# A change to a kernel

A Trainium2 kernel in raw Bass. Each change is traced through the code before it is run; then its result is given, and at the end why.

## The inputs

From the reference program:

~~~python
kernel_name = 'mk_adaln_d1_jaxref_r4_ba4b26'
_drawn_inputs = setup_inputs
def setup_inputs(seed: int=0):
    np.random.seed(seed)
    _w = jnp.asarray
    def _L0_attn_setup():
        import jax, jax.numpy as jnp
        import numpy as np
        NUM_HEADS = 16
        key = jax.random.key(seed)
        k1, k2, k3, k4 = jax.random.split(key, 4)
        B, N, D = (4, 512, 256)
        inputs = jax.random.normal(k1, (B, N, D), dtype=jnp.float32)
        w_in = jax.random.normal(k2, (3 * D, D), dtype=jnp.float32) * D ** (-0.5)
        w_out = jax.random.normal(k3, (D, D), dtype=jnp.float32) * D ** (-0.5)
        b_out = jax.random.normal(k4, (D,), dtype=jnp.float32) * 0.02
        return {'inputs': inputs, 'w_in': w_in, 'w_out': w_out, 'b_out': b_out}
    _L0_attn_in = _L0_attn_setup()
    def _L0_ffn_setup():
        import jax, jax.numpy as jnp
        import numpy as np
        DIM = 256
        def _reference_tuple_inner(x, W_r, W_k, W_v, mu_r, mu_k):
            B, T, C = x.shape
            x_prev = jnp.concatenate([jnp.zeros((B, 1, C), x.dtype), x[:, :-1, :]], axis=1)
            xr = mu_r * x + (1.0 - mu_r) * x_prev
            xk = mu_k * x + (1.0 - mu_k) * x_prev
            r = jax.nn.sigmoid(jnp.einsum('btc,dc->btd', xr, W_r))
            k = jnp.einsum('btc,dc->btd', xk, W_k)
            k_act = jnp.square(jax.nn.relu(k))
            out = r * jnp.einsum('btc,dc->btd', k_act, W_v)
            new_state = x[:, -1, :]
            return (out, new_state)
        key = jax.random.key(seed)
        ks = jax.random.split(key, 6)
        B, T, C = (8, 512, DIM)
        x = jax.random.normal(ks[0], (B, T, C), dtype=jnp.float32)
        s = 1.0 / np.sqrt(C)
        W_r = jax.random.uniform(ks[1], (C, C), jnp.float32, -s, s)
        W_k = jax.random.uniform(ks[2], (C, C), jnp.float32, -s, s)
        W_v = jax.random.uniform(ks[3], (C, C), jnp.float32, -s, s)
        mu_r = jax.random.uniform(ks[4], (C,), jnp.float32)
        mu_k = jax.random.uniform(ks[5], (C,), jnp.float32)
        return {'x': x, 'W_r': W_r, 'W_k': W_k, 'W_v': W_v, 'mu_r': mu_r, 'mu_k': mu_k}
    _L0_ffn_in = _L0_ffn_setup()
    _L0_c = _w((lambda *s: np.random.randn(*s).astype(np.float32) * 0.05)(8, 256))
    _L0_wmod = _w((lambda *s: np.random.randn(*s).astype(np.float32) * 0.05)(256, 6 * 256) * 256 ** (-0.5))
    _d = {'L0_attn_inputs': _L0_attn_in['inputs'], 'L0_attn_w_in': _L0_attn_in['w_in'], 'L0_attn_w_out': _L0_attn_in['w_out'], 'L0_attn_b_out': _L0_attn_in['b_out'], 'L0_ffn_W_r': _L0_ffn_in['W_r'], 'L0_ffn_W_k': _L0_ffn_in['W_k'], 'L0_ffn_W_v': _L0_ffn_in['W_v'], 'L0_ffn_mu_r': _L0_ffn_in['mu_r'], 'L0_ffn_mu_k': _L0_ffn_in['mu_k'], 'L0_c': _L0_c, 'L0_wmod': _L0_wmod}
    _x0 = _d['L0_attn_inputs']
    _d['L0_attn_inputs'] = jax.random.normal(jax.random.fold_in(jax.random.key(seed), 1), (8, 1024, 256), dtype=_x0.dtype)
    del _x0
    return _d
def setup_inputs(seed=0):
    import zlib
    import numpy as np
    out = dict(_drawn_inputs(seed))
    spreads = {}
    factors = {'L0_attn_b_out': 25.454,
     'L0_ffn_W_r': 8.0,
     'L0_ffn_W_k': 3.02,
     'L0_ffn_W_v': 2.769,
     'L0_ffn_mu_r': 8.0,
     'L0_ffn_mu_k': 5.006}
    for name, (base, spread) in spreads.items():
        noise = np.random.default_rng([zlib.crc32(name.encode()), seed]).standard_normal(out[name].shape)
        drawn = base * np.exp(spread * noise) if base else spread * noise
        out[name] = jnp.asarray(drawn.astype(out[name].dtype))
    for name, factor in factors.items():
        out[name] = (out[name] * factor).astype(out[name].dtype)
    return out
~~~

## The kernel

This version passes the check below. Parts that the changes do not touch are left out, as marked.

~~~python
from contextlib import ExitStack
import concourse.bass as bass
from concourse import mybir
F32 = mybir.dt.float32
F32R = mybir.dt.float32r
BF16 = mybir.dt.bfloat16
I32 = mybir.dt.int32
ALU = mybir.AluOpType
ACT = mybir.ActivationFunctionType
AX_X = mybir.AxisListType.X
P = 128
B, N, D, H = 8, 1024, 256, 16
HD = D // H
KC = D // P
NT = N // P
G = 4
HALF = 512
QT = 256
STEPS = 12
EPS = 1e-5
SCALE = float(HD) ** -0.5
MASKED = -3.0e38
Q_PARTS = (0, 0, 0, 1, 1, 2)
K_PARTS = (0, 1, 2, 0, 1, 0)
ROWS = len(Q_PARTS) * HD
MROWS = 3
FILL = 2 * len(Q_PARTS) * 16
COL_STEPS = [(P * j, HALF, j) for j in range(4)] + [(max(HALF, P * j), N, j) for j in range(NT)]
DIAGONAL = [t for t, (q0, _, j) in enumerate(COL_STEPS) if q0 == P * j]
COL_HEADS = [{1: 4, 2: 2, 3: 1, 4: 1}[(q1 - q0) // P] for q0, q1, _ in COL_STEPS]
COL_FIRST = [sum(G // n for n in COL_HEADS[:t]) for t in range(STEPS + 1)]
COLS = COL_FIRST[STEPS]
MT0_AFTER = 3
def row_units():
    units = []
    for i in range(NT):
        spans = [(0, P * (i + 1))] if i < 4 else [(0, HALF), (HALF, P * (i + 1))]
        for second, (k0, k1) in enumerate(spans):
            width = k1 - k0
            heads = min(G, HALF // width)
            heads = 1 if heads == 3 else heads
            units += [(i, range(h, h + heads), k0, k1, second) for h in range(0, G, heads)]
    return units
ROW_UNITS = row_units()
FIRST_HALF = sum(1 for u in ROW_UNITS if u[0] < 4)
MT0 = FIRST_HALF + MT0_AFTER
ORDER = ROW_UNITS[:MT0] + ["mt0"] + ROW_UNITS[MT0:]
MT1 = len(ORDER)
UNITS = MT1 + 1
PER_STEP = [3, 3, 3, 3, 4, 4, 4, 4, 4, 3, 3, 1]
assert sum(PER_STEP) == len(ORDER)
V_STEPS, QK_STEPS, T_STEPS = (0, 1, 2, 3), (4, 6, 7, 8), (4, 6, 8, 10)
BACK_UNITS = ("out", "norm", "recept", "key", "value")
BACK_STEPS = dict(zip(BACK_UNITS, (2, 5, 9, 10, 13)))
BACK_END = 15
TAIL_LAG = 5
W_QK, W_V, W_O, W_R, W_K, W_F = 0, 1024, 1536, 2048, 2560, 3072
W_ALL = 3584
def build(nc, x, w_in_t, w_out_t, b_out, w_r_t, w_k_t, w_v_t, mu_r, mu_k, c_t, wmod, out):
    x_tiles = x.rearrange("b (t p) c -> b p t c", p=P)
    out_tiles = out.rearrange("b (t p) c -> b p t c", p=P)
    def wait(eng, sem, value):
        if not (isinstance(value, int) and value <= 0):
            eng.wait_ge(sem, value)
    with ExitStack() as ctx:
        def sb(name, shape, dt=F32):
            return ctx.enter_context(nc.sbuf_tensor(name, shape, dt))
        def ps(name, shape, dt=F32):
            return ctx.enter_context(nc.psum_tensor(name, shape, dt))
        def sem(name):
            return ctx.enter_context(nc.semaphore(name))
        passed = {name: sem(f"passed_{name}") for name in ("sp", "pool", "dve")}
        def wait_apart(eng, name, semaphore, value):
            if not (isinstance(value, int) and value <= 0):
                eng.wait_ge(semaphore, value)
                eng.sem_inc(passed[name], 1)
# ... lines 77 to 141 left out
        gate_rows = nc.dram_tensor("gate_rows", (B, 3 * D), F32, kind="Internal").ap()
        recip_rows = [nc.dram_tensor(f"recip_rows{i}", (H, HALF), F32, kind="Internal").ap() for i in range(2)]
# ... lines 144 to 222 left out
        def attends(kind):
            return kind in ("start", "second", "mid", "last")
        def fronts(kind):
            return kind in ("first", "start", "second", "mid")
        def backs(kind):
            return kind in ("second", "mid", "last", "drain")
        def has_rows(kind, s):
            return fronts(kind) if s == G - 1 else attends(kind)
        def has_late(kind, s):
            return backs(kind) if s == 0 else attends(kind)
        def pipeline(eng, body):
            body(-1, "first")
            body(0, "start")
            body(1, "second")
            with eng.Fori(2, B - 1) as b:
                body(b, "mid")
            body(B - 1, "last")
            body(B, "drain")
        def timeline(b, kind):
            if kind == "drain":
                for t in range((G - 1) * TAIL_LAG + BACK_END):
                    at = [(b - 1, G - 1, t + STEPS)] + [(b, s, t - TAIL_LAG * s) for s in range(G)]
                    yield 0, t, [(bb, s, u) for bb, s, u in at if 0 <= u < BACK_END]
                return
            for s in range(G):
                for t in range(STEPS):
                    at = []
                    if s > 0 and backs(kind):
                        at.append((b, s - 1, t + STEPS))
                    if s == 0 and kind in ("mid", "last"):
                        at.append((b - 1, G - 1, t + STEPS))
                    if backs(kind):
                        at.append((b, s, t))
                    yield s, t, [(bb, ss, u) for bb, ss, u in at if u < BACK_END]
        def exp_index(b, s, c):
            return b * (COLS * G) + (COLS * s + c)
        def bank_of(position, period):
            if position >= 3:
                return position % 3, 3
            last = max(p for p in range(period) if p % 3 == position)
            return position, position + period - last
        def val_index(b, s, t):
            return b * (STEPS * G) + (STEPS * s + t)
        def unit_index(b, s, u):
            return b * (UNITS * G) + (UNITS * (s + 1) + u)
        def quarters(b, s):
            return b * G + (s - G)
        def front_unit(b, kind, s, t):
            if s == 0 and attends(kind):
                if t in V_STEPS:
                    k = V_STEPS.index(t)
                    return "v", k, b * 4 + (k + 1)
                if t in QK_STEPS:
                    k = QK_STEPS.index(t)
                    return "qk", 4 + k, b * 8 + (4 + k + 1)
            if s == 1 and fronts(kind) and t in T_STEPS:
                k = T_STEPS.index(t)
                return "transposed", k, b * 4 + (4 + k + 1)
            if s == 2 and fronts(kind) and t in QK_STEPS:
                k = QK_STEPS.index(t)
                return "qk", k, b * 8 + (8 + k + 1)
            return None
        def back_unit(bb, s, u):
            for name, step in BACK_STEPS.items():
                if u == step:
                    return name, quarters(bb, s) + 1
            return None
        def dense_units(b, kind):
            units = []
            for s, t, at in timeline(b, kind):
                f = front_unit(b, kind, s, t)
                if f:
                    units.append((s, t, f[0], f[2]))
                for item in at:
                    u = back_unit(*item)
                    if u:
                        units.append((s, t, *u))
            return units
        BEFORE = {"start": "first", "second": "start", "mid": "second", "last": "mid", "drain": "last"}
        def gaps(t):
            first, n = sum(PER_STEP[:t]), PER_STEP[t]
            out = [[] for _ in range(5)]
            for k in range(n):
                out[k * 5 // n].append(first + k)
            return out
        def residual(bb, s):
            return xq_tail[s] if isinstance(bb, int) and bb == B else xq[s % 2][:]
        block = ctx.enter_context(nc.Block())
        @block.sync
        def _(sp):
# ... lines 313 to 328 left out
            def hold(semaphore, value):
                wait_apart(sp, "sp", semaphore, value)
            def fill_stacks(b, s, half, sides):
                buf = s % 2
                hold(cols_ready, exp_index(b, s - 2, COLS if half else COL_FIRST[8]))
                hold(parts_done, b * 8 + (8 * (s // 4) + 4 * (s % 4 // 2) + 2 * (half + 1)))
                lo = 64 * (s % 2)
                cols = slice(HALF * half, HALF * (half + 1))
                for side in sides:
                    stack, parts, which = ((q_stack, q_parts, Q_PARTS), (k_stack, k_parts, K_PARTS))[side]
                    for r, part in enumerate(which):
                        sp.dma_start(stack[buf][HD * r:HD * (r + 1), :, cols],
                                     parts[part][lo:lo + 64, cols]).then_inc(stack_filled[buf][half], 16)
            def place_values(b, s, half):
                hold(val_copied, b * (2 * G) + (2 * s + half + 1))
                cols = slice(HALF * half, HALF * (half + 1))
                sp.dma_start(att[64 * (s % 2):64 * (s % 2) + 64, s // 2, cols],
                             val_out[half][0:P:2, :]).then_inc(att_placed[half], 16)
                sp.dma_start(sums[half][32 * s:32 * s + 32, :],
                             val_out[half][1:P:32, :]).then_inc(att_placed[half], 16)
# ... lines 349 to 359 left out
            def load_residual(b, s):
                if isinstance(b, int) and b == B:
                    hold(val_done, val_index(b, 0, 0) - 1)
                    sp.dma_start(xq_tail[s], x_tiles[b - 1, :, 2 * s:2 * s + 2, :]).then_inc(xq_tail_in[s], 16)
                else:
                    hold(out_stored[s % 2], (b * 2 + (s // 2 - 2)) * 16)
                    sp.dma_start(xq[s % 2][:], x_tiles[bass.ds(b - 1, 1), :, 2 * s:2 * s + 2, :]
                                 ).then_inc(xq_in[s % 2], 16)
            def load_gates(b):
                hold(x1_done, quarters(b, 0))
                sp.dma_start(gates_att[:].rearrange("p a n -> p (a n)"),
                             gate_rows[bass.ds(b - 1, 1), 0:2 * D].partition_broadcast(P)).then_inc(gates_att_in, 16)
            def load_mix_gate(b):
                hold(out_done, quarters(b, 0))
                sp.dma_start(gates_mix[:], gate_rows[bass.ds(b - 1, 1), 2 * D:3 * D].partition_broadcast(P)
                             ).then_inc(gates_mix_in, 16)
            def body(b, kind):
                for s in range(1 if kind == "drain" else G):
                    if has_rows(kind, s):
                        fill_stacks(b, s + 1, 1, (0,))
                    if backs(kind) and s == 0:
                        load_gates(b)
                    if backs(kind):
                        for quarter in range(G) if kind == "drain" else [s]:
                            load_residual(b, quarter)
                    if has_late(kind, s):
                        if s == 1:
                            hold(att_done, b * 2)
                        if s == 0:
                            place_values(b - 1, G - 1, 1)
                        else:
                            place_values(b, s - 1, 1)
                    if has_rows(kind, s) and not attends(kind):
                        fill_stacks(b, s + 1, 1, (1,))
                    if fronts(kind) and s == (1 if kind == "first" else 0):
                        hold(xn_a_done, b * 4 + 4)
                        sp.dma_start(xa[:], x_tiles[bass.ds(b + 1, 1)]).then_inc(xa_in, 16)
                    if attends(kind):
                        hold(max_done, unit_index(b, s - 1, MT1) + 1)
                        for part in range(3):
                            sp.dma_start(q_stack[s % 2][ROWS + part:ROWS + part + 1, :, HALF:N],
                                         max_rows[1][G * part:G * part + G, :]).then_inc(max_placed[1], 16)
                        if has_rows(kind, s):
                            fill_stacks(b, s + 1, 1, (1,))
                    if backs(kind) and s == 0:
                        load_mix_gate(b)
                        spread_recips(b - 1, 1)
                    if attends(kind):
                        if s == 0:
                            hold(att_done, b * 2 - 1)
                        place_values(b, s, 0)
                    if has_rows(kind, s):
                        hold(max_done, unit_index(b, s, MT0) + 1)
                        for part in range(3):
                            sp.dma_start(q_stack[(s + 1) % 2][ROWS + part:ROWS + part + 1, :, 0:HALF],
                                         max_rows[0][G * part:G * part + G, :]).then_inc(max_placed[0], 16)
                    if fronts(kind) if s >= 2 else attends(kind):
                        fill_stacks(b, s + 2, 0, (0, 1))
                    if attends(kind) and s == G - 1:
                        spread_recips(b, 0)
# ... lines 420 to 424 left out
        def _(pool):
# ... lines 426 to 439 left out
            def rstd(var, mv, out_t, mv_done, var_done, rstd_done, count):
                wait_apart(pool, "pool", mv_done, count)
                nc.gpsimd.tensor_scalar(var[:], mv[:, :, 1], EPS, None, ALU.add).then_inc(var_done, 1)
                pool.wait_ge(var_done, count)
                nc.gpsimd.tensor_tensor(out_t[:], var[:], neg_half[:], ALU.pow).then_inc(rstd_done, 1)
            def select(b, s, t):
                wait_apart(pool, "pool", exp_done, exp_index(b, s, COL_FIRST[t + 1]))
                w = weights[:, t % 2, :, 0:P]
                nc.gpsimd.affine_select(out=w, in_=w, compare_op=ALU.is_ge, fill=0.0, base=0,
                                        pattern=[[0, G], [1, P]], channel_multiplier=-1).then_inc(sel_done, 1)
            def front(b, kind, s, t):
                unit = front_unit(b, kind, s, t - 1)
                if unit and unit[0] == "qk":
                    _, k, count = unit
                    side = (q_parts, k_parts)[k % 2]
                    cols = slice(HALF * (k % 4 // 2), HALF * (k % 4 // 2 + 1))
                    wait_apart(pool, "pool", free["qk"], count)
                    nc.gpsimd.tensor_copy(side[1][:, cols], qk_rest[:]).then_inc(part2_done, 1)
                    pool.wait_ge(part2_done, count)
                    nc.gpsimd.tensor_tensor(side[2][:, cols], qk_rest[:], side[1][:, cols],
                                            ALU.subtract).then_inc(parts_done, 1)
                if unit and unit[0] == "transposed":
                    _, k, count = unit
                    cols = slice(QT * k, QT * (k + 1))
                    pool.wait_ge(free["transposed"], count)
                    nc.gpsimd.tensor_tensor(h_lo[:, :, cols], h_full[:], h_hi[:, :, cols].bitcast(F32),
                                            ALU.subtract).then_inc(h_lo_done, 1)
                if s == 1 and fronts(kind) and t + 2 in T_STEPS:
                    k = T_STEPS.index(t + 2)
                    rstd(var_a, mv_a, rstd_a, mv_a_done, var_a_done, rstd_a_done, b * 4 + (4 + k + 1))
            def back(b, s, u):
                q = quarters(b, s)
                tail = isinstance(b, int) and b == B
                xr = residual(b, s)
                if u == 1:
                    if tail:
                        pool.wait_ge(xq_tail_in[s], 16)
                    else:
                        pool.wait_ge(xq_in[s % 2], (b * 2 + (s // 2 - 1)) * 16)
                    if s == 0:
                        pool.wait_ge(gates_att_in, b * 16)
                    gb = gates_att[:, 1:2, :].broadcast_to([P, 2, D])
                    nc.gpsimd.tensor_tensor(xr, xr, gb, ALU.add).then_inc(xb_done, 1)
                    pool.wait_ge(o_hi_done, q + 1)
                    nc.gpsimd.tensor_tensor(o_lo[:], att_n[:, :, QT * s:QT * (s + 1)], o_hi[:].bitcast(F32),
                                            ALU.subtract).then_inc(o_lo_done, 1)
                if u == 4:
                    rstd(var_c, mv_c, rstd_c, mv_c_done, var_c_done, rstd_c_done, q + 1)
                if u == 6:
                    now, before = h2[s % 2], h2[1 - s % 2]
                    wait_apart(pool, "pool", mixed_done, q * 2)
                    if s == 0:
                        nc.gpsimd.memset(now[:, :, 0:1], 0.0).then_inc(prev_col_done, 1)
                    else:
                        nc.gpsimd.tensor_copy(now[:, :, 0:1], before[:, :, QT:QT + 1]).then_inc(prev_col_done, 1)
                    pool.wait_ge(prev_col_done, q + 1)
                    pool.wait_ge(free["norm"], q + 1)
                    nc.gpsimd.tensor_tensor(h2_diff[:], now[:, :, 1:1 + QT], now[:, :, 0:QT],
                                            ALU.subtract).then_inc(diff_done, 1)
                if u == 8:
                    wait(pool, ready["key"], q)
                    for m in range(2):
                        pool.wait_ge(mix_hi_done, q * 2 + (m + 1))
                        nc.gpsimd.tensor_tensor(mix_lo[:, m], mixed[:, m], mix_hi[:, m].bitcast(F32),
                                                ALU.subtract).then_inc(mix_lo_done, 1)
                if u == 11:
                    pool.wait_ge(k_hi_done, q + 1)
                    nc.gpsimd.tensor_tensor(k_lo[:], k_sq[:], k_hi[:].bitcast(F32), ALU.subtract
                                            ).then_inc(k_lo_done, 1)
                if u == 14:
                    if s == 0:
                        pool.wait_ge(gates_mix_in, b * 16)
                    pool.wait_ge(free["value"], q + 1)
                    gh = gates_mix[:].rearrange("p (a n) -> p a n", a=1).broadcast_to([P, 2, D])
                    nc.gpsimd.tensor_tensor(mix_out[:], mix_out[:], gh, ALU.mult).then_inc(scaled_done, 1)
                    pool.wait_ge(scaled_done, q + 1)
                    nc.gpsimd.tensor_tensor(xr, xr, mix_out[:], ALU.add).then_inc(out_done, 1)
                    pool.wait_ge(out_done, q + 1)
                    nc.gpsimd.dma_start(out_tiles[bass.ds(b - 1, 1), :, 2 * s:2 * s + 2, :], xr
                                        ).then_inc(out_stored_tail if tail else out_stored[s % 2], 16)
            def body(b, kind):
                for s, t, at in timeline(b, kind):
                    if attends(kind) and t in DIAGONAL:
                        select(b, s, t)
                    front(b, kind, s, t)
                    for item in at:
                        back(*item)
            pipeline(nc.gpsimd, body)
        @block.scalar
        def _(act):
            act.wait_ge(w_loaded, 96)
            nc.scalar.activation(w_hi[:], w_raw, ACT.Copy).then_inc(w_hi_done, 1)
            act.wait_ge(small_loaded, 80)
            nc.scalar.activation(c_tanh, c_sb, ACT.Tanh, scale=0.5).then_inc(tanh_done, 1)
            act.wait_ge(setup_done, 3)
            def exps(b, s, t, c):
                q0, q1, _ = COL_STEPS[t]
                n = COL_HEADS[t]
                h = (c - COL_FIRST[t]) * n
                act.wait_ge(cols_ready, exp_index(b, s, c) + 1)
                if h == 0:
                    wait(act, val_done, val_index(b, s, t) - 1)
                bank, _ = bank_of(COLS * s + c, COLS * G)
                nc.scalar.activation(weights[:, t % 2, h:h + n, 0:q1 - q0],
                                     col_ps[bank][:, 0:n * (q1 - q0)].rearrange("p (h q) -> p h q", h=n),
                                     ACT.Exp, scale=SCALE).then_inc(exp_done, 1)
            def copy_values(b, s, half):
                act.wait_ge(val_done, val_index(b, s, 12 if half else 4))
                wait(act, att_placed[half], (b * G + s) * 32)
                nc.scalar.activation(val_out[half][:], val_ps[:], ACT.Copy).then_inc(val_copied, 1)
            def front(b, kind, s, t):
                unit = front_unit(b, kind, s, t)
                if not unit:
                    return
                name, k, count = unit
                act.wait_ge(ready[name], count)
                if name == "v":
                    if k == 0:
                        wait(act, val_done, val_index(b, 0, 0))
                    nc.scalar.activation(v_ones[:, 2 * k:2 * k + 2, :, :, 0],
                                         dense_ps[:].rearrange("p a (h d) -> p a h d", h=H), ACT.Copy
                                         ).then_inc(free["v"], 1)
                if name == "qk":
                    if k % 4 == 0:
                        for i in range(2):
                            for half in range(2):
                                wait(act, stack_filled[i][half], (b * 2 + (1 if s == 0 else 2)) * FILL)
                    side, half = (q_parts, k_parts)[k % 2], k % 4 // 2
                    nc.scalar.activation(side[0][:, HALF * half:HALF * (half + 1)], dense_flat, ACT.Copy
                                         ).then_inc(part1_done, 1)
                if name == "transposed":
                    if k == 0:
                        act.wait_ge(mod_a_done, b + 2)
                    wait(act, h_lo_done, count - 1)
                    for c in range(KC):
                        nc.scalar.activation(h_full[:, c, :], dense_ps[:, c, :], ACT.Identity,
                                             bias=mod_front[:, c:c + 1], scale=mod_front[:, 2 + c:3 + c])
                    for c in range(KC):
                        last = nc.scalar.activation(h_hi[:, c, QT * k:QT * (k + 1)], dense_ps[:, c, :],
                                                    ACT.Identity, bias=mod_front[:, c:c + 1],
                                                    scale=mod_front[:, 2 + c:3 + c])
                    last.then_inc(free["transposed"], 1)
            def back(b, s, u):
                q = quarters(b, s)
                if u == 1:
                    act.wait_ge(att_done, b * 2 - (1 if s < 2 else 0))
                    wait(act, ready["out"], q)
                    nc.scalar.activation(o_hi[:], att_n[:, :, QT * s:QT * (s + 1)], ACT.Copy).then_inc(o_hi_done, 1)
                if u == 6:
                    act.wait_ge(ready["norm"], q + 1)
                    if s == 0:
                        act.wait_ge(mod_c_done, b)
                    for c in range(KC):
                        last = nc.scalar.activation(h2[s % 2][:, c, 1:1 + QT], dense_ps[:, c, :], ACT.Identity,
                                                    bias=mod_back[:, c:c + 1], scale=mod_back[:, 2 + c:3 + c])
                    last.then_inc(free["norm"], 1)
                if u == 8:
                    wait(act, ready["key"], q)
                    for m in range(2):
                        act.wait_ge(mixed_done, q * 2 + (m + 1))
                        nc.scalar.activation(mix_hi[:, m], mixed[:, m], ACT.Copy).then_inc(mix_hi_done, 1)
                if u == 10:
                    act.wait_ge(ready["recept"], q + 1)
                    wait(act, free["value"], q)
                    nc.scalar.activation(recept[:], dense_ps[:], ACT.Tanh, scale=0.5).then_inc(free["recept"], 1)
                if u == 11:
                    act.wait_ge(ready["key"], q + 1)
                    nc.scalar.activation(k_relu[:], dense_ps[:], ACT.Relu).then_inc(free["key"], 1)
                    act.wait_ge(free["key"], q + 1)
                    wait(act, ready["value"], q)
                    nc.scalar.activation(k_sq[:], k_relu[:], ACT.Square)
                    nc.scalar.activation(k_hi[:], k_relu[:], ACT.Square).then_inc(k_hi_done, 1)
            def body(b, kind):
                for s, t, at in timeline(b, kind):
                    units = range(COL_FIRST[t], COL_FIRST[t + 1]) if attends(kind) else ()
                    for c in units[:len(units) // 2]:
                        exps(b, s, t, c)
                    for item in at:
                        back(*item)
                    for c in units[len(units) // 2:]:
                        exps(b, s, t, c)
                    if t == 0 and has_late(kind, s):
                        copy_values(*((b - 1, G - 1) if s == 0 else (b, s - 1)), 1)
                    if t == 4 and attends(kind):
                        copy_values(b, s, 0)
                    front(b, kind, s, t)
            pipeline(nc.scalar, body)
        @block.vector
        def _(dve):
            for i in range(2):
                nc.vector.memset(k_stack[i][ROWS:ROWS + MROWS, :, :], 1.0)
            dve.wait_ge(w_hi_done, 1)
            nc.vector.tensor_tensor(w_lo[:], w_raw, w_hi[:].bitcast(F32), ALU.subtract).then_inc(setup_done, 1)
            dve.wait_ge(tanh_done, 1)
            nc.vector.scalar_tensor_tensor(c_silu, c_tanh, 1.0, c_sb, ALU.add, ALU.mult).then_inc(setup_chain, 1)
            dve.wait_ge(setup_chain, 1)
            nc.vector.tensor_scalar(c_silu, c_silu, 0.5, None, ALU.mult).then_inc(silu_done, 1)
            dve.wait_ge(mod_ready, 1)
            mods = mod_t[:].rearrange("p (b i) -> p b i", i=8)
            nc.vector.tensor_copy(mods, col_ps[0][:, 0:8 * B].rearrange("p (i b) -> p b i", b=B)
                                  ).then_inc(setup_chain, 1)
            dve.wait_ge(setup_chain, 2)
            for i in (2, 6):
                last = nc.vector.tensor_scalar(mods[:, :, i:i + 2], mods[:, :, i:i + 2], 1.0, None, ALU.add)
            last.then_inc(setup_done, 1)
            gate_in = dense_flat[0:B, :]
            nc.vector.tensor_copy(gate_val, gate_in).then_inc(setup_chain, 1)
            dve.wait_ge(setup_chain, 3)
            nc.vector.tensor_scalar(gate_abs, gate_val, -1.0, None, ALU.mult).then_inc(setup_chain, 1)
            nc.vector.tensor_scalar(gate_sgn, gate_val, 0.0, 2.0, ALU.is_ge, ALU.mult).then_inc(setup_chain, 1)
            dve.wait_ge(setup_chain, 5)
            nc.vector.tensor_tensor(gate_abs, gate_abs, gate_val, ALU.max).then_inc(setup_chain, 1)
            dve.wait_ge(setup_chain, 6)
            nc.vector.tensor_scalar(gate_abs, gate_abs, 0.25, None, ALU.max).then_inc(setup_chain, 1)
            nc.vector.tensor_scalar(gate_sgn, gate_sgn, -1.0, None, ALU.add).then_inc(setup_chain, 1)
            dve.wait_ge(setup_chain, 8)
            nc.vector.tensor_tensor(gate_val, gate_abs, gate_sgn, ALU.mult).then_inc(setup_chain, 1)
            dve.wait_ge(setup_chain, 9)
            dve.wait_ge(small_loaded, 80)
            nc.vector.tensor_copy(gate_out[:, 0, :], gate_val[:, 0:D])
            nc.vector.tensor_tensor(gate_out[:, 1, :], gate_val[:, 0:D], b_rows, ALU.mult)
            nc.vector.tensor_scalar(gate_out[:, 2, :], gate_val[:, D:2 * D], 0.5, None, ALU.mult
                                    ).then_inc(gates_done, 1)
            dve.wait_ge(gate_stored, 16)
            nc.vector.memset(zero_col[:], 0.0).then_inc(setup_done, 1)
            dve.wait_ge(setup_done, 3)
            def maximum(b, s, u):
                at = unit_index(b, s, u)
                bank = row_ps[bank_of(UNITS * ((s + 1) % G) + u, UNITS * G)[0]]
                dve.wait_ge(rows_ready, at + 1)
                if u == MT1 or ORDER[u] == "mt0":
                    half = int(u == MT1)
                    wait(dve, max_placed[half], (b * G + (s + 1)) * 48)
                    nc.vector.tensor_copy(max_rows[half][:], bank[:].bitcast(BF16)[0:3 * G, 0:HALF]
                                          ).then_inc(max_done, 1)
                    return
                i, heads, k0, k1, second = ORDER[u]
                dest = (max_b[:, i - 4] if second else max_a[:, i])[:, heads[0]:heads[-1] + 1]
                nc.vector.reduce_max(dest, bank[:, 0:len(heads) * (k1 - k0)].rearrange(
                    "p (h k) -> p h k", h=len(heads)), AX_X).then_inc(max_done, 1)
                if u == FIRST_HALF - 1:
                    split_max(b, s, 0, at + 1)
                if u == MT1 - 1:
                    split_max(b, s, 1, at + 1)
            def split_max(b, s, half, upto):
                chain = b * (7 * G) + (7 * (s + 1) + 3 * half)
                dve.wait_ge(max_done, upto)
                src = max_a[:, 4 * half:4 * half + 4]
                parts = max_parts[half]
                if half:
                    nc.vector.tensor_tensor(src, src, max_b[:], ALU.max).then_inc(max_chain, 1)
                    chain = chain + 1
                    dve.wait_ge(max_chain, chain)
                nc.vector.tensor_scalar(parts[:, :, 0:G], src, -1.0, None, ALU.mult).then_inc(max_chain, 1)
                dve.wait_ge(max_chain, chain + 1)
                nc.vector.scalar_tensor_tensor(max_rest[:], src, -1.0, parts[:, :, 0:G], ALU.mult,
                                               ALU.subtract).then_inc(max_chain, 1)
                dve.wait_ge(max_chain, chain + 2)
                nc.vector.tensor_copy(parts[:, :, G:2 * G], max_rest[:]).then_inc(max_chain, 1)
                dve.wait_ge(max_chain, chain + 3)
                nc.vector.tensor_tensor(parts[:, :, 2 * G:3 * G], max_rest[:], parts[:, :, G:2 * G],
                                        ALU.subtract).then_inc(max_split, 1)
            def layernorm_stats(src, stats, mv, stats_done, mv_done, count):
                for i in range(2):
                    last = nc.vector.bn_stats(stats[:, i, :], src[:, i, :])
                last.then_inc(stats_done, 1)
                wait_apart(dve, "dve", stats_done, count)
                for i in range(2):
                    last = nc.vector.bn_aggr(mv[:, i, :], stats[:, i, :])
                last.then_inc(mv_done, 1)
            def layernorm_apply(src, mv, rstd, dst, rstd_done, done, count):
                dve.wait_ge(rstd_done, count)
                for i in range(2):
                    last = nc.vector.tensor_scalar(dst[:, i, :], src[:, i, :], mv[:, i, 0:1], rstd[:, i:i + 1],
                                                   ALU.subtract, ALU.mult)
                last.then_inc(done, 1)
            def front(b, kind, s, t):
                if not (s == 1 and fronts(kind)):
                    return
                if t == 0:
                    nc.vector.tensor_copy(mod_front[:], mod_t[:, bass.ds(b * 8 + 8, 4)]).then_inc(mod_a_done, 1)
                if t + 1 in T_STEPS:
                    k = T_STEPS.index(t + 1)
                    wait(dve, ready["transposed"], b * 4 + (4 + k))
                    layernorm_apply(xa[:, 2 * k:2 * k + 2, :], mv_a, rstd_a, xn_a, rstd_a_done, xn_a_done,
                                    b * 4 + (4 + k + 1))
                if t + 2 in T_STEPS:
                    k = T_STEPS.index(t + 2)
                    if k == 0:
                        dve.wait_ge(xa_in, b * 16 + 32)
                    layernorm_stats(xa[:, 2 * k:2 * k + 2, :], stats_a, mv_a, stats_a_done, mv_a_done,
                                    b * 4 + (4 + k + 1))
            def rest_of_qk(b, kind, s, t):
                unit = front_unit(b, kind, s, t)
                if unit and unit[0] == "qk":
                    _, k, count = unit
                    side, half = (q_parts, k_parts)[k % 2], k % 4 // 2
                    dve.wait_ge(part1_done, count)
                    wait(dve, parts_done, count - 1)
                    nc.vector.tensor_tensor(qk_rest[:], dense_flat,
                                            side[0][:, HALF * half:HALF * (half + 1)],
                                            ALU.subtract).then_inc(free["qk"], 1)
            def reciprocals(b, half):
                dve.wait_ge(att_placed[half], b * (32 * G) + 32 * G)
                nc.vector.reciprocal(sums[half][:], sums[half][:]).then_inc(recip_done, 1)
            def back(b, s, u):
                q = quarters(b, s)
                xr = residual(b, s)
                if u == 0 and s < 2:
                    dve.wait_ge(recip_in[s], b * 32)
                    wait(dve, o_lo_done, quarters(b, 0) - (2 if s == 0 else 0))
                    cols = slice(HALF * s, HALF * (s + 1))
                    nc.vector.tensor_tensor(att_n[:, :, cols], att[:, :, cols], recips[:], ALU.mult
                                            ).then_inc(att_done, 1)
                if u == 0 and s == 0:
                    nc.vector.tensor_copy(mod_back[:], mod_t[:, bass.ds(b * 8 - 4, 4)]).then_inc(mod_c_done, 1)
                if u == 3:
                    dve.wait_ge(ready["out"], q + 1)
                    ga = gates_att[:, 0:1, :].broadcast_to([P, 2, D])
                    nc.vector.tensor_tensor(gated[:], dense_ps[:], ga, ALU.mult).then_inc(free["out"], 1)
                    dve.wait_ge(free["out"], q + 1)
                    dve.wait_ge(xb_done, q + 1)
                    nc.vector.tensor_tensor(xr, xr, gated[:], ALU.add).then_inc(x1_done, 1)
                if u == 4:
                    dve.wait_ge(x1_done, q + 1)
                    layernorm_stats(xr, stats_c, mv_c, stats_c_done, mv_c_done, q + 1)
                if u == 5:
                    wait(dve, ready["norm"], q)
                    layernorm_apply(xr, mv_c, rstd_c, xn_c, rstd_c_done, xn_c_done, q + 1)
                if u == 7:
                    dve.wait_ge(diff_done, q + 1)
                    wait(dve, mix_lo_done, q * 2)
                    for m in range(2):
                        for c in range(KC):
                            last = nc.vector.scalar_tensor_tensor(
                                mixed[:, m, c, :], h2_diff[:, c, :], mus[:, m, c:c + 1],
                                h2[s % 2][:, c, 0:QT], ALU.mult, ALU.add)
                        last.then_inc(mixed_done, 1)
                if u == 14:
                    dve.wait_ge(ready["value"], q + 1)
                    wait(dve, out_done, q)
                    nc.vector.scalar_tensor_tensor(mix_out[:], recept[:], 1.0, dense_ps[:], ALU.add, ALU.mult
                                                   ).then_inc(free["value"], 1)
            def body(b, kind):
                for s, t, at in timeline(b, kind):
                    units = gaps(t) if has_rows(kind, s) else [[]] * 5
                    if t == 0 and attends(kind):
                        maximum(b, s - 1, MT1)
                    for u in units[0]:
                        maximum(b, s, u)
                    for item in at:
                        back(*item)
                    front(b, kind, s, t)
                    for u in units[1] + units[2] + units[3]:
                        maximum(b, s, u)
                    rest_of_qk(b, kind, s, t)
                    for u in units[4]:
                        maximum(b, s, u)
                    if t == 8 and s == G - 1 and attends(kind):
                        reciprocals(b, 0)
                    if t == 4 and s == 0 and backs(kind):
                        reciprocals(b - 1, 1)
            pipeline(nc.vector, body)
        @block.tensor
        def _(pe):
            pe.wait_ge(silu_done, 1)
            silu = c_silu.rearrange("p (k b) -> p k b", k=KC)
            for i, col in enumerate((0, P, D, D + P, 3 * D, 3 * D + P, 4 * D, 4 * D + P)):
                for c in range(KC):
                    nc.tensor.matmul(col_ps[0][:, B * i:B * (i + 1)], wmod_sb[:, c, col:col + P], silu[:, c, :],
                                     start=(c == 0), stop=(c == KC - 1))
            for i, col in enumerate((2 * D, 5 * D)):
                for c in range(KC):
                    last = nc.tensor.matmul(dense_ps[0:B, i, :], silu[:, c, :], wmod_sb[:, c, col:col + D],
                                            start=(c == 0), stop=(c == KC - 1))
            last.then_inc(mod_ready, 1)
            pe.wait_ge(consts_done, 1)
            pe.wait_ge(setup_done, 3)
            def score_columns(b, s, t, c):
                q0, q1, j = COL_STEPS[t]
                n = COL_HEADS[t]
                if c in (0, COL_FIRST[4]):
                    pe.wait_ge(max_placed[t // 4], b * (48 * G) + 48 * (s + 1))
                bank, ago = bank_of(COLS * s + c, COLS * G)
                wait(pe, exp_done, exp_index(b, s, c) + (1 - ago))
                for i in range(n):
                    h = (c - COL_FIRST[t]) * n + i
                    last = nc.tensor.matmul(col_ps[bank][:, i * (q1 - q0):(i + 1) * (q1 - q0)],
                                            k_stack[s % 2][:, h, P * j:P * (j + 1)],
                                            q_stack[s % 2][:, h, q0:q1], start=(i == 0), stop=(i == n - 1),
                                            skip_group_check=True)
                last.then_inc(cols_ready, 1)
            def row_unit(b, s, u):
                at = unit_index(b, s, u)
                number, ago = bank_of(UNITS * ((s + 1) % G) + u, UNITS * G)
                bank = row_ps[number]
                if u in (0, FIRST_HALF):
                    pe.wait_ge(stack_filled[(s + 1) % 2][int(u > 0)], (b * 2 + ((s + 1) // 2 + 1)) * FILL)
                wait(pe, max_done, at + (1 - ago))
                if u == MT1 or ORDER[u] == "mt0":
                    half = int(u == MT1)
                    pe.wait_ge(max_split, b * (2 * G) + (2 * (s + 1) + half + 1))
                    for i in range(4):
                        last = nc.tensor.transpose(bank[:].bitcast(BF16)[0:3 * G, P * i:P * (i + 1)],
                                                   max_parts[half][:, i, :], ident_bf[:])
                    last.then_inc(rows_ready, 1)
                    return
                i, heads, k0, k1, _ = ORDER[u]
                width = k1 - k0
                stack = (s + 1) % 2
                diagonal = k1 == P * (i + 1)
                for n, h in enumerate(heads):
                    end = n == len(heads) - 1
                    last = nc.tensor.matmul(bank[:, n * width:(n + 1) * width],
                                            q_stack[stack][0:ROWS, h, P * i:P * (i + 1)],
                                            k_stack[stack][0:ROWS, h, k0:k1],
                                            start=(n == 0), stop=(end and not diagonal), skip_group_check=True)
                    if diagonal:
                        last = nc.tensor.matmul(bank[:, (n + 1) * width - P:(n + 1) * width], ident_bf[:],
                                                causal[:], start=False, stop=end, skip_group_check=True)
                last.then_inc(rows_ready, 1)
            def values(b, s, t):
                q0, q1, j = COL_STEPS[t]
                base = 0 if t < 4 else HALF
                if t in DIAGONAL:
                    pe.wait_ge(sel_done, b * (8 * G) + (8 * s + DIAGONAL.index(t) + 1))
                else:
                    pe.wait_ge(exp_done, exp_index(b, s, COL_FIRST[t + 1]))
                if t in (0, 4):
                    wait(pe, val_copied, b * (2 * G) + (2 * s + t // 4))
                if s == 0 and t in (0, 2, 8):
                    pe.wait_ge(free["v"], b * 4 + {0: 1, 2: 2, 8: 4}[t])
                for h in range(G):
                    last = nc.tensor.matmul(val_ps[32 * h:32 * h + 32, q0 - base:q1 - base],
                                            v_ones[:, j, G * s + h].rearrange("p d a -> p (d a)"),
                                            weights[:, t % 2, h, 0:q1 - q0],
                                            start=(j == 0), stop=(q0 == P * j and q1 == q0 + P),
                                            skip_group_check=True)
                last.then_inc(val_done, 1)
            def product(dst, a_hi, a_lo, b_hi, b_lo):
                for c in range(KC):
                    nc.tensor.matmul(dst, a_hi(c), b_hi(c), start=(c == 0), stop=False)
                    nc.tensor.matmul(dst, a_hi(c), b_lo(c), start=False, stop=False)
                    last = nc.tensor.matmul(dst, a_lo(c), b_hi(c), start=False, stop=(c == KC - 1))
                return last
            def w(part, at, n, lo=0, hi=None):
                return lambda c: part[:, at + c * n + lo:at + c * n + (n if hi is None else hi)]
            def qk_unit(chunk, k):
                side, half = k % 2, k // 2
                at = D * side + P * chunk
                cols = slice(HALF * half, HALF * (half + 1))
                return product(dense_flat, w(w_hi, W_QK, 512, at, at + P), w(w_lo, W_QK, 512, at, at + P),
                               lambda c: h_hi[:, c, cols], lambda c: h_lo[:, c, cols])
            def transposes(src):
                for i in range(2):
                    for c in range(KC):
                        last = nc.tensor.transpose(dense_ps[:, c, P * i:P * (i + 1)], src[:, i, P * c:P * (c + 1)],
                                                   ident[:])
                return last
            def tokens_times(a_hi, a_lo, at):
                for i in range(2):
                    cols = slice(P * i, P * (i + 1))
                    last = product(dense_ps[:, i, :], lambda c: a_hi[:, c, cols], lambda c: a_lo[:, c, cols],
                                   w(w_hi, at, D), w(w_lo, at, D))
                return last
            def front(unit):
                name, k, count = unit
                if name == "v":
                    for i in range(2):
                        cols = slice(P * (2 * k + i), P * (2 * k + i + 1))
                        last = product(dense_ps[:, i, :], lambda c: h_hi[:, c, cols], lambda c: h_lo[:, c, cols],
                                       w(w_hi, W_V, D), w(w_lo, W_V, D))
                if name == "qk":
                    if k == 0:
                        pe.wait_ge(h_lo_done, (count - 1) // 2 + 4)
                    last = qk_unit(k // 4, k % 4)
                if name == "transposed":
                    pe.wait_ge(xn_a_done, count)
                    last = transposes(xn_a)
                last.then_inc(ready[name], 1)
            def back(b, s, u):
                unit = back_unit(b, s, u)
                if not unit:
                    return
                name, count = unit
                if name == "out":
                    pe.wait_ge(o_lo_done, count)
                    last = tokens_times(o_hi[:], o_lo[:], W_O)
                if name == "norm":
                    pe.wait_ge(xn_c_done, count)
                    last = transposes(xn_c)
                if name == "recept":
                    pe.wait_ge(mix_lo_done, count * 2 - 1)
                    last = tokens_times(mix_hi[:, 0], mix_lo[:, 0], W_R)
                if name == "key":
                    pe.wait_ge(mix_lo_done, count * 2)
                    for m in range(KC):
                        last = product(dense_ps[:, m, :], w(w_hi, W_K, D, P * m, P * (m + 1)),
                                       w(w_lo, W_K, D, P * m, P * (m + 1)),
                                       lambda c: mix_hi[:, 1, c, :], lambda c: mix_lo[:, 1, c, :])
                if name == "value":
                    pe.wait_ge(k_lo_done, count)
                    last = tokens_times(k_hi[:], k_lo[:], W_F)
                last.then_inc(ready[name], 1)
            def body(b, kind):
                dense = dense_units(b, kind)
                before = [None] if kind == "first" else [dense_units(b - 1, BEFORE[kind])[-1]]
                def claim_dense():
                    if before[0]:
                        pe.wait_ge(free[before[0][2]], before[0][3])
                    before[0] = dense.pop(0)
                for s, t, at in timeline(b, kind):
                    cols = attends(kind)
                    late = (b, s, t - 1) if t else (b - 1, G - 1, STEPS - 1) if s == 0 else (b, s - 1, STEPS - 1)
                    has_values = cols if t else has_late(kind, s)
                    unit = front_unit(b, kind, s, t)
                    backs_now = [item for item in at if back_unit(*item)]
                    work = (4 * cols + 4 * has_values + 6 * bool(unit) + 6 * len(backs_now)) or 1
                    rows = iter(range(sum(PER_STEP[:t]), sum(PER_STEP[:t + 1])) if has_rows(kind, s) else ())
                    total, state = (PER_STEP[t] if has_rows(kind, s) else 0), [0, 0]
                    def rows_after(amount):
                        state[0] += amount
                        while state[1] < min(total, (total * state[0] + work // 2) // work):
                            row_unit(b, s, next(rows))
                            state[1] += 1
                    for c in range(COL_FIRST[t], COL_FIRST[t + 1]) if cols else ():
                        score_columns(b, s, t, c)
                        if t:
                            rows_after(COL_HEADS[t])
                    if t == 0 and cols:
                        row_unit(b, s - 1, MT1)
                        rows_after(4)
                    if has_values:
                        values(*late)
                        rows_after(4)
                    if unit:
                        claim_dense()
                        front(unit)
                        rows_after(6)
                    for item in backs_now:
                        claim_dense()
                        back(*item)
                        rows_after(6)
                    rows_after(work)
            pipeline(nc.tensor, body)
def kernel(**inputs):
# ... lines 986 to 1004 left out
    args = [nc.dram_tensor(f"in_{n}", a.shape, F32, kind="ExternalInput").ap() for n, a in arrays.items()]
    out = nc.dram_tensor("out", (B, N, D), F32, kind="ExternalOutput").ap()
# ... lines 1007 to 1010 left out
~~~

## The check

Each version is built for the chip and then run in the instruction-level simulator with its race detector on. The run must end, and the outputs must be finite and agree with the reference within bounds. A version can fail by a data race, a semaphore race, a deadlock, NaN or inf, wrong values, a read of memory that it has not written, or a refusal by the build. The simulator fills memory that was never written with NaN and refuses most reads of bytes that still belong to an earlier tile.

## Change 1, to the kernel above

~~~diff
--- before.py
+++ after.py
@@ -548,7 +548,7 @@
                 wait(act, att_placed[half], (b * G + s) * 32)
                 nc.scalar.activation(val_out[half][:], val_ps[:], ACT.Copy).then_inc(val_copied, 1)
             def front(b, kind, s, t):
-                unit = front_unit(b, kind, s, t)
+                unit = front_unit(b, kind, s, t - 1)
                 if not unit:
                     return
                 name, k, count = unit
@@ -612,17 +612,20 @@
             def body(b, kind):
                 for s, t, at in timeline(b, kind):
                     units = range(COL_FIRST[t], COL_FIRST[t + 1]) if attends(kind) else ()
-                    for c in units[:len(units) // 2]:
+                    first, later = len(units) // 2, max(0, len(units) - 1)
+                    front(b, kind, s, t)
+                    for c in units[:first]:
+                        exps(b, s, t, c)
+                    for c in units[first:later]:
                         exps(b, s, t, c)
                     for item in at:
                         back(*item)
-                    for c in units[len(units) // 2:]:
+                    for c in units[later:]:
                         exps(b, s, t, c)
                     if t == 0 and has_late(kind, s):
                         copy_values(*((b - 1, G - 1) if s == 0 else (b, s - 1)), 1)
                     if t == 4 and attends(kind):
                         copy_values(b, s, 0)
-                    front(b, kind, s, t)
             pipeline(nc.scalar, body)
         @block.vector
         def _(dve):
@@ -730,7 +733,7 @@
                     layernorm_stats(xa[:, 2 * k:2 * k + 2, :], stats_a, mv_a, stats_a_done, mv_a_done,
                                     b * 4 + (4 + k + 1))
             def rest_of_qk(b, kind, s, t):
-                unit = front_unit(b, kind, s, t)
+                unit = front_unit(b, kind, s, t - 1)
                 if unit and unit[0] == "qk":
                     _, k, count = unit
                     side, half = (q_parts, k_parts)[k % 2], k % 4 // 2
@@ -790,10 +793,10 @@
                     for item in at:
                         back(*item)
                     front(b, kind, s, t)
-                    for u in units[1] + units[2] + units[3]:
+                    for u in units[1]:
                         maximum(b, s, u)
                     rest_of_qk(b, kind, s, t)
-                    for u in units[4]:
+                    for u in units[2] + units[3] + units[4]:
                         maximum(b, s, u)
                     if t == 8 and s == G - 1 and attends(kind):
                         reciprocals(b, 0)
~~~

### Trace

1. The diff, in order.
 - ACT `front` now looks up `front_unit(b, kind, s, t - 1)`. This touches reads of `dense_ps`, writes of `v_ones`, `q_parts`/`k_parts[0]`, `h_full` and `h_hi`, and `part1_done`, `free["v"]`, `free["transposed"]`.
 - ACT `body`: `front` moves from the end of a step to its start. `back` now sits before the last exp of a step instead of at half.
 - DVE `rest_of_qk` uses `t - 1` (`qk_rest`, `free["qk"]`).
 - DVE `body`: `rest_of_qk` runs after `units[1]`, and the maxima of groups 2, 3 and 4 follow it.

2. Is a unit dropped or repeated at an edge? The unit steps are V 0..3, QK 4,6,7,8 and T 4,6,8,10. With `t - 1` they are consumed at 1..4, at 5,7,8,9 and at 5,7,9,11. All lie inside 0..11 of the same `s`. At t=0 the lookup is -1, which is in no tuple. Counts are unchanged, so each `ready` and `free` value keeps its meaning. The slices cover every exp once: 4 units give first=2, later=3; 2 give 1,1; 1 gives 0,0; the empty tuple gives 0,0.

3. Can ACT block on its own future at step start? `act.wait_ge(ready[name], count)` at step t needs PE's unit of step t-1. Before that unit PE issues the scores of t-1, `values` of t-2 and some rows, then claims. The scores need exps three banks back, all from ACT step t-1 or earlier. `values` t-2 needs exps or the select of t-2. ACT has finished those before step t.

4. V units, s=0. PE step 0 runs v0, and ACT copies it at step 1. PE `values(b,0,0)` in step 1 waits `free["v"] >= 4b+1`, met by that first ACT instruction. `values` t=2 runs in PE step 3 and needs 4b+2, given at ACT step 2. t=8 needs 4b+4, given at ACT step 4. The overwrite of `v_ones` at k=0 waits `val_index(b,0,0)`, reached in PE step 0 before v0 because the late values come first.

5. Two dense units in one PE step are the sharper case: the second claim needs the first's release, now in ACT's next step.
 - s=0, t=1: v1, then value (u=13). The value claim needs `free["v"] = 4b+2`, ACT step 2. ACT step 1 needs the step 1 scores, already issued, and in u=1 `att_done`, from DVE step 0. ACT then reaches step 2 and finds v1 ready. DVE waits for value only in step 2 (u=14), so it still serves step 1 rows.
 - s=0, t=2: v2, then out. v2's claim needs `free["value"]`, DVE step 2, whose `units[0]` is one row. PE has work 20 and total 3; after 4 units of score work (12+10)//20 = 1 row is out. Out then needs ACT step 3's front, whose input v2 is issued.
 - s=1, t=10: transposed, then key. Transposed claims `free["recept"]`, ACT step 10 back, which needs only one of that step's two exps first. Key claims the transposed release at ACT step 11 start; its `h_lo_done` wait of count-1 is Pool step 9. ACT's u=11 wait for key comes after this front, so the order holds.

6. Does DVE need rows PE has not issued before its claim? Once `rest_of_qk` is in step t, PE's claim in step t waits for DVE to pass `units[0]` and `units[1]`.
 - t=5: PER_STEP 4 gives groups [r0],[r1],[r2],[r3],[]. PE work is 4+4+6 = 14 because of norm; after scores and values, (4·8+7)//14 = 2 rows are out. DVE handles r0 and r1, then releases `free["qk"]`, so norm's claim passes.
 - t=7 and t=8: qk units, the same 14 and 4, two rows out.
 - t=9: recept, PER_STEP 3, groups [r0],[r1],[],[r2],[]; (3·8+7)//14 = 2 rows out.
 The old placement after `units[3]` would have needed r2 or r3, which PE holds behind the claim; the moved line avoids exactly this. With s=2 the figures are the same. Kind "start" has no backs, so t=5 and t=9 have no claim; kind "first" has no rows at s=2.

7. DVE before `rest_of_qk`: at t=5 the u=5 back waits `rstd_c_done`, Pool step 4. At t=7, u=7 waits `diff_done`, Pool step 6, fed by ACT's u=6. Neither needs step t's qk release. `parts_done >= count-1` at t=8 needs Pool step 7's subtract, fed by DVE step 7; at t=9 it needs Pool step 8's, which stands after `select` on step 8 exps and before Pool's u=8. No cycle appears.

8. Pool's own `front` already uses `t - 1`; it now waits on DVE in the same step index. DVE step t waits only on earlier Pool steps before releasing, so Pool proceeds. SP's `fill_stacks(b,2,0)` needs `parts_done` 8b+6, Pool step 7, and the half-1 fill needs 8b+8, Pool step 9; both remain ahead of their s=1 row readers.

9. Data hazards from the delay. `dense_ps` is rewritten by PE only after `claim_dense` on the previous unit's `free`; for qk that is incremented by DVE, after `part1_done`, so ACT and DVE reads are serial too. Writes to `q_parts[0]` still wait all four `stack_filled` at k%4==0, now one step later. `qk_rest` is guarded by `parts_done`, `h_full` by `h_lo_done`. `h_hi` is rewritten after `ready["transposed"]`; the PE readers precede it, and MATMULs complete in program order by the Trainium skill's PSUM page.

10. `mod_front`: the last ACT read moves to s=1, step 11. DVE rewrites it at s=1, t=0 of the next batch. Between them DVE waits `part1_done` at s=2, t=5, incremented by ACT after those reads, so the write is ordered.

11. The later `back` on ACT at t=6 follows three exps rather than two. Those need PE scores that precede PE's claim of `free["norm"]`, and the interleaved rows need DVE only up to step 5. `copy_values` at t=4 follows v3's front; it waits values t=3, issued in PE step 4 before that step's qk unit. `att_placed` comes from SP, whose printed holds refer to earlier work.

12. `spread_recips` is partly left out; its call position and reciprocals' positions are untouched. Semaphores keep one incrementing engine each, so no wait gains a second source.

13. Weighing: no buffer, shape or count changes, so build refusal has no source. The riskiest point is the same-step loop between PE's claim and DVE's `rest_of_qk`, closed by `for u in units[1]` placed before it with exactly two rows issued. The two-unit steps close through ACT's `front` at step start. The forecast is a pass, with a missed cycle as the residual risk.

Verdict before the run: it passes the check (chance of passing: 88 in 100).

### Result

The version passed the check.

## Why change 1 passed

A near version deadlocked:

~~~text
DeadlockException: Deadlock detected!
simulate(): machine quiescent with 6 timeline(s) still parked — deadlock:
  Core 0: PE waits for ACT, ACT waits for PE.
  The program has branches, so an instruction said to be still to come may never run.
  Core 0: PE is stuck at I-10993 (EventSemaphore, just before kernel.py:884): free_v (Sem156) is 9 and must be >= 10. ACT I-3539 (Activation, kernel.py:559) adds 1 on each pass of its loop, and ACT is stuck in that loop at I-3561; 7 more instructions would add to it.
[cut]
~~~

From that version to this one:

~~~diff
--- before.py
+++ after.py
@@ -614,7 +614,7 @@
                     units = range(COL_FIRST[t], COL_FIRST[t + 1]) if attends(kind) else ()
                     first, later = len(units) // 2, max(0, len(units) - 1)
+                    front(b, kind, s, t)
                     for c in units[:first]:
                         exps(b, s, t, c)
-                    front(b, kind, s, t)
                     for c in units[first:later]:
                         exps(b, s, t, c)
~~~

The tight place is a PE step that holds two dense units, since the second `claim_dense()` needs the first unit's release and ACT now gives that one step later. At s=0, t=1 PE issues v1. It then claims `dense_ps` for the value unit of the item `(b - 1, G - 1, t + STEPS)` (u=13), which needs `free["v"]` at 4b+2. ACT gives it in step 2.

In the passing version `front(b, kind, s, t)` is ACT's first work there. It waits only for `ready["v"]`, already signalled by v1.

The near version put `for c in units[:first]` ahead of it. Step 2 has two column units, so `first` is 1 and one exp came first. That exp waits on `cols_ready` for scores that PE issues in step 2, behind its step 1 claim.

The message fits: "free_v (Sem156) is 9 and must be >= 10" is 4b+2 with b=2, the first batch where `kind in ("mid", "last")` adds the u=13 item at s=0. That ACT was parked on `cols_ready` at I-3561 is likely; the message does not name that semaphore.

The rule comes from the code: a release that a claim needs must not follow work that PE issues only after the claim. The DVE side holds because `rest_of_qk` follows only `units[0]` and `units[1]`, two rows that PE issues before its claim.

On a chip. No chip run of this version is shown, and a pass in the simulator leaves that open.

The trace in hindsight. The forecast was right. Step 5 decided it: it took up v1 followed by value and needed `free["v"] = 4b+2` from ACT step 2, the very wait on which the near version stopped. It did not spell out that an exp ahead of `front` would close the cycle. Step 6 settled the DVE side, and its counts hold on recount: (4·8+7)//14 = 2 and (3·8+7)//14 = 2 rows. Step 13 ranked the DVE placement as riskiest; the near run shows the ACT placement to be as tight. Step 12 touched the partly left-out `spread_recips` without resting on its body. The pass settles the trace's residual doubt of a missed cycle in the simulator only.

To carry over. When the release of a shared PSUM buffer moves one step later on an engine, list every claim of that buffer by the matmul engine that needs the moved release, also where a step holds only one claim, and check that nothing ahead of the release in its new step waits for work issued after that claim.
